# A change to a kernel

A Trainium2 kernel in Tile. Each change is traced through the code before it is run; then its result is given, and at the end why.

## The inputs

The reference program's inputs, by name, type and shape:

~~~text
r_user_embedding: float32 [1024, 128]
r_item_historical_embedding: float32 [1024, 100, 128]
r_item_embedding: float32 [1024, 128]
r_mask: int32 [1024, 100]
r_sequential_length: int32 [1024]
L0_rec_gru_Wih: float32 [384, 128]
L0_rec_gru_Whh: float32 [384, 128]
L0_rec_gru_bih: float32 [384]
L0_rec_gru_bhh: float32 [384]
L0_rec_att_W0: float32 [80, 512]
L0_rec_att_b0: float32 [80]
L0_rec_att_W1: float32 [40, 80]
L0_rec_att_b1: float32 [40]
L0_rec_att_W2: float32 [1, 40]
L0_rec_att_b2: float32 [1]
L0_rec_aug_Wr: float32 [128, 256]
L0_rec_aug_br: float32 [128]
L0_rec_aug_Wu: float32 [128, 256]
L0_rec_aug_bu: float32 [128]
L0_rec_aug_Wh: float32 [128, 256]
L0_rec_aug_bh: float32 [128]
L0_rec_ph_W0: float32 [200, 640]
L0_rec_ph_b0: float32 [200]
L0_rec_ph_W1: float32 [80, 200]
L0_rec_ph_b1: float32 [80]
L0_rec_ph_W2: float32 [1, 80]
L0_rec_ph_b2: float32 [1]
~~~

## The kernel

This version passes the check below. Parts that the changes do not touch are left out, as marked.

~~~python
from contextlib import ExitStack
import concourse.bass as bass
import concourse.tile as tile
from concourse import mybir
from concourse.bass import ts
from concourse.masks import make_identity
from concourse._compat import with_exitstack
F32 = mybir.dt.float32
BF16 = mybir.dt.bfloat16
I32 = mybir.dt.int32
U8 = mybir.dt.uint8
AF = mybir.ActivationFunctionType
ALU = mybir.AluOpType
AX = mybir.AxisListType
PSUM = bass.MemoryType.PSUM
DRAM = bass.MemoryType.DRAM
P = 128
B = 1024
T = 100
HB = 512
NH = B // HB
NG = B // P
GH = HB // P
R = 32
KH = HB // R
NK = B // R
A0, A1 = 80, 40
M0, M1 = 200, 80
MC = 100
QA, QB = (2, 3), (3, 2)
# ... lines 31 to 34 left out
SC = tuple(R * b + A1 - R for b in QB)
# ... lines 36 to 39 left out
ENDS = (*range(8, 89, 8), 92, 96, T)
G = 4
WHOLE = 2
READ = [G] * WHOLE + [2 * G] * ((T - WHOLE * G) // (2 * G))
READ += [T - sum(READ)] * (sum(READ) < T)
FIRST = [sum(READ[:q]) for q in range(len(READ))]
AHEAD = 2
GATHER = 70
EIGHTH, FALL, LEAST = 8, 41, 96
SPARE = (10, 40)
ROOM = [[EIGHTH * (HB + n) - FALL * t for t in range(T)] for n in SPARE]
WIDTHS = [
# ... lines 52 to 54 left out
def kernel_body(ctx: ExitStack, tc: tile.TileContext, a: dict, out: bass.AP):
    nc = tc.nc
    const = ctx.enter_context(tc.tile_pool(name="const", bufs=1))
    dram = ctx.enter_context(tc.tile_pool(name="dram", bufs=1, space=DRAM))
    keys_d = [
        dram.tile([B, n * P] if q < WHOLE else [NK * P, n * R], F32, name=f"keys_d{q}")
        for q, n in enumerate(READ)
    ]
    mask_d = dram.tile([T, B], BF16, name="mask_d")
    inv_d = dram.tile([B, 2], I32, name="inv_d")
    over_d = dram.tile([1, 1], I32, name="over_d")
    att_d = [dram.tile([T, HB], F32, name=f"att_d{i}") for i in range(NH)]
    pooled_d = dram.tile([B, P], F32, name="pooled_d")
    rlen_d = dram.tile([NG, P], F32, name="rlen_d")
    part_d = dram.tile([B, M0], F32, name="part_d")
    def load(name, shape, src=None, dt=F32):
        t = const.tile(shape, dt, name=name)
        nc.sync.dma_start(out=t, in_=a[name] if src is None else src)
        return t
    ident = const.tile([P, P], F32, name="ident")
    item = const.tile([P, B], F32, name="item")
    hist = const.tile([P, B], F32, name="hist")
    pooled = const.tile([P, NK, R], F32, name="pooled")
    idx = const.tile([P, GH, NH * 2], I32, name="idx")
    idx_k = const.tile([P, KH, NH], I32, name="idx_k")
    h3 = [const.tile([P, HB], F32, name=f"h3_{i}") for i in range(NH)]
    mid = ctx.enter_context(tc.tile_pool(name="mid", bufs=2))
    later = {}
    def gather(dst, src, g, i):
        nc.gpsimd.indirect_dma_start(
            out=dst,
            out_offset=None,
            in_=src,
            in_offset=bass.IndirectOffsetOnAxis(ap=idx[:, g, 2 * i : 2 * i + 1], axis=0),
        )
    rows = {}
    def load_rows(q, i, width, tiles):
        n = READ[q]
        if q < WHOLE:
            tag = "whole" if q else "once"
            r = rows[q, i] = tiles.tile([P, GH, n * P], F32, tag=tag, name="rows", bufs=NH)
            for g in range(GH):
                gather(r[:, g, :], keys_d[q], g, i)
                yield
            return
        r = rows[q, i] = tiles.tile([P, KH, n * R], F32, tag="rows", name="rows")
        for k in range(-(-width // R)):
            if later.get("pace") is not None:
                nc.gpsimd.tensor_copy(r[:, k, 0:1], later["pace"])
            nc.gpsimd.indirect_dma_start(
                out=r[:, k, :],
                out_offset=None,
                in_=keys_d[q],
                in_offset=bass.IndirectOffsetOnAxis(ap=idx_k[:, k, i : i + 1], axis=0),
            )
            yield
    def all_of(steps):
        for _ in steps:
            pass
    def gru_phase(pools):
        wih = const.tile([P, 3, P], F32, name="wih")
        nc.sync.dma_start(out=wih, in_=a["wih"])
        xp = pools.enter_context(tc.tile_pool(name="xp", bufs=8))
        x_first = xp.tile([P, HB], F32, name="x")
# ... lines 119 to 121 left out
        x_second = xp.tile([P, HB], F32, name="x")
        nc.sync.dma_start(out=x_second, in_=a["hist_x"][0][:, HB:])
        whh = load("whh", [P, 3, P])
        pre = pools.enter_context(tc.tile_pool(name="pre", bufs=1))
        brz = const.tile([P, 2], F32, name="brz")
        nc.vector.tensor_add(brz, bih[:, 0:2], bhh[:, 0:2])
        nc.gpsimd.memset(hist, 0.0)
        table = pre.tile([P, 1], F32, name="table")
        nc.scalar.activation(table, hist[:, 0:1], AF.Sigmoid)
        wk, wkq, wq, w12, bm = [], [], [], [], []
        for i in range(NH):
            for l, n in ((wk, "wk"), (wkq, "wkq"), (wq, "wq"), (w12, "w12_")):
                l.append(const.tile([P, P], F32, name=f"{n}{i}"))
                nc.gpsimd.memset(l[i], 0.0)
            bm.append(const.tile([P, 1], F32, name=f"bm{i}"))
            nc.gpsimd.memset(bm[i], 0.0)
        s_bs = []
        for j in range(2 * NH):
            s_bs.append(const.tile([P, HB], F32, name=f"s_b{j}"))
            nc.gpsimd.memset(s_bs[j], 0.0)
        q0 = pre.tile([P, B], F32, name="q0")
        hp = pools.enter_context(tc.tile_pool(name="hp", bufs=6))
        wp = pools.enter_context(tc.tile_pool(name="wp", bufs=2))
        sp = pools.enter_context(tc.tile_pool(name="sp", bufs=2))
        kp = pools.enter_context(tc.tile_pool(name="kp", bufs=8))
        ps = pools.enter_context(tc.tile_pool(name="ps", bufs=6, space=PSUM))
        pa = pools.enter_context(tc.tile_pool(name="pa", bufs=2, space=PSUM))
# ... lines 149 to 164 left out
        def item_part():
            for i in range(NH):
                pq = pa.tile([P, HB], F32, tag="a", name="pq")
                nc.tensor.matmul(
                    pq, lhsT=wq[i], rhs=item[:, ts(i, HB)], start=True, stop=True
                )
                nc.scalar.activation(q0[:, ts(i, HB)], pq, AF.Identity, bias=bm[i])
        def load_later():
            once = dict(tag="once")
            mask_ti = mid.tile([T, B], I32, name="mask_ti", **once)
            nc.sync.dma_start(out=mask_ti, in_=a["mask_ti"])
            yield
            mask_tb = mid.tile([T, B], BF16, name="mask_tb", **once)
# ... lines 178 to 180 left out
            on = pre.tile([P, NK, T], U8, name="on")
            later["on"] = on
            for i in reversed(range(NH)):
                mask_i = mid.tile([P, KH, T], I32, name="mask_i", **once)
# ... lines 185 to 193 left out
            len_i = pre.tile([P, NG], I32, name="len_i")
            nc.sync.dma_start(out=len_i, in_=a["len_i"].rearrange("(g p) -> p g", p=P))
            step_i = pre.tile([P, T], I32, name="step_i")
            nc.gpsimd.iota(step_i, pattern=[[1, T]], base=0, channel_multiplier=0)
            ids = pre.tile([P, NG, 2], I32, name="ids")
            nc.gpsimd.iota(ids[:, :, 0], pattern=[[P, NG]], base=0, channel_multiplier=1)
            rooms = []
            for n in SPARE:
                rooms.append(pre.tile([1, T], I32, name=f"room_i{n}"))
# ... lines 203 to 209 left out
            length = pre.tile([P, NG], F32, name="length")
            nc.scalar.copy(length, len_i)
            step = pre.tile([P, T], F32, name="step")
            nc.scalar.copy(step, step_i)
            own = pre.tile([P, NG], F32, name="own")
            nc.scalar.copy(own, ids[:, :, 0])
            room = []
            for n, room_i in zip(SPARE, rooms):
                room.append(pre.tile([1, T], F32, name=f"room{n}"))
                nc.scalar.copy(room[-1], room_i)
            yield
            alive = mid.tile([P, NG, T], F32, name="alive", **once)
# ... lines 222 to 227 left out
            ones = pre.tile([P, 1], F32, name="ones")
            nc.gpsimd.memset(ones, 1.0)
            rlen = pre.tile([P, NG], F32, name="rlen")
            nc.vector.reciprocal(rlen, length)
            nc.sync.dma_start(out=rlen_d.rearrange("g p -> p g"), in_=rlen)
            len_r = mid.tile([P, B], I32, name="len_r", **once)
            nc.sync.dma_start(out=len_r, in_=a["len_i"].partition_broadcast(P))
            yield
            count = ps.tile([1, T], F32, tag="g", name="count")
# ... lines 237 to 240 left out
            over = pre.tile([1, len(SPARE)], F32, name="over")
# ... lines 242 to 252 left out
            over_i = pre.tile([1, 1], I32, name="over_i")
# ... lines 254 to 256 left out
            order = mid.tile([P, B], F32, name="order", **once)
            nc.scalar.copy(order, len_r)
            yield
            row = mid.tile([P, B], F32, name="row", **once)
# ... lines 261 to 272 left out
            r3 = pre.tile([P, 1], F32, name="r3")
            quarter = pre.tile([P, 1], F32, name="quarter")
# ... lines 275 to 283 left out
            place = pre.tile([P, NG], F32, name="place")
# ... lines 285 to 292 left out
            rank = pre.tile([P, NG], F32, name="rank")
            rank_i = pre.tile([P, NG], I32, name="rank_i")
            for g in range(NG):
                above = mid.tile([P, B], F32, name="above", **once)
# ... lines 297 to 319 left out
            place_i = pre.tile([P, KH, NH, 2], I32, name="place_i")
            len_k = pre.tile([P, NK], I32, name="len_k")
# ... lines 322 to 332 left out
            last = pre.tile([P, NK], F32, name="last")
            nc.scalar.copy(last, len_k)
            column = pre.tile([P, R], F32, name="column")
            nc.vector.tensor_scalar(column, step[:, :R], quarter, None, ALU.add)
            yield
            used = pre.tile([P, NK, R], U8, name="used")
# ... lines 339 to 346 left out
            for n, shape in (
                ("wr", [P, 2, P]),
                ("wu", [P, 2, P]),
                ("wh", [P, 2, P]),
                ("br", [P, 1]),
                ("bu", [P, 1]),
                ("bh", [P, 1]),
                ("m0", [P, 5, M0]),
                ("c0", [MC, M0 // MC]),
                ("m1", [MC, M0 // MC, M1]),
                ("c1", [M1, 1]),
                ("m2", [M1, 1]),
            ):
                later[n] = load(n, shape)
                if len(shape) > 2:
                    yield
            later["c2"] = load("c2", [P, 1], a["c2"].rearrange("a b -> (a b)").partition_broadcast(P))
        class Half:
            def __init__(self, i):
                self.i = i
                self.cols = ts(i, HB)
                self.ks = ts(i, KH)
                self.h = {}
                self.mv = self.first = None
                self.todo = []
                self.x = {0: x_second if i else x_first}
                self.m = {}
                self.kt = {}
                self.s_bs = s_bs[i::NH]
            def load(self, t, again=False):
                if t or again:
                    x = xp.tile([P, HB], F32, name="x")
                    nc.sync.dma_start(out=x, in_=a["hist_x"][t][:, self.cols])
                    self.x[t] = x
            def load_mask(self, t):
                m = xp.tile([P, HB], BF16, name="m")
                nc.sync.dma_start(
                    out=m, in_=mask_d[t, self.cols].partition_broadcast(P)
                )
                self.m[t] = m
            def history(self, t):
                acc = hist[:, self.cols]
                x, m = self.x.pop(t), self.m.pop(t)
                d = wp.tile([P, HB], F32, tag="kw", name="xm")
                nc.gpsimd.tensor_mul(d, x, m)
                nc.gpsimd.tensor_add(acc, acc, d)
            def gru(self, t, after_gate, after_sum):
                x = self.x[t]
                h = self.h[t - 1] if t else hist[:, self.cols]
                hn = hp.tile([P, HB], F32, tag="h", name="hn")
                self.h[t] = hn
                def gate(g, parts):
                    p = ps.tile([P, HB], F32, tag="g", name=f"ps{g}")
                    for j, (w, v) in enumerate(parts):
                        nc.tensor.matmul(
                            p,
                            lhsT=w[:, g, :],
                            rhs=v,
                            start=(j == 0),
                            stop=(j == len(parts) - 1),
                        )
                    return p
                both = ((wih, x), (whh, h)) if t else ((wih, x),)
                pr = gate(0, both)
                r = wp.tile([P, HB], F32, tag="r", name="r")
                nc.scalar.activation(r, pr, AF.Sigmoid, bias=brz[:, 0:1])
                after_gate()
                if t:
                    ph = gate(2, ((whh, h),))
                pi = gate(2, ((wih, x),))
                pz = gate(1, both)
                u = wp.tile([P, HB], F32, tag="u", name="u")
                if t:
                    nc.vector.scalar_tensor_tensor(
                        out=u,
                        in0=ph,
                        scalar=bhh[:, 2:3],
                        in1=r,
                        op0=ALU.add,
                        op1=ALU.mult,
                    )
                else:
                    nc.vector.tensor_scalar_mul(u, r, bhh[:, 2:3])
                nc.vector.tensor_add(pi, pi, u)
                nc.scalar.activation(pi, pi, AF.Tanh, bias=bih[:, 2:3])
                nc.scalar.activation(pz, pz, AF.Sigmoid, bias=brz[:, 1:2])
                after_sum()
                d = wp.tile([P, HB], F32, tag="d", name="d")
# ... lines 435 to 437 left out
            def transpose(self, t):
                q, n = divmod(t, G)
                h = self.h.pop(t) if t < T - 1 else self.h[t]
                if n == 0:
                    self.kt[q] = kp.tile([P, KH, G, R], F32, name="kt")
                kt = self.kt[q]
                nc.vector.transpose(kt[:, :, n, :], h.rearrange("p (k r) -> p k r", r=R))
                if q < WHOLE:
                    to = keys_d[q][self.cols, :].rearrange(
                        "(k r) (n a c) -> n a r k c", r=R, n=G, c=R
                    )
                    for p in range(P // R):
                        nc.sync.dma_start(
                            out=to[n, p], in_=kt[p * R : (p + 1) * R, :, n, :]
                        )
                elif n == G - 1:
                    row, part = divmod(q - WHOLE, 2)
                    nc.sync.dma_start(
                        out=keys_d[WHOLE + row].rearrange("(k p) m -> p k m", p=P)[
                            :, self.ks, ts(part, G * R)
                        ],
                        in_=kt.rearrange("p k n c -> p k (n c)"),
                    )
            def product(self, t):
                h = self.h[t]
                kq = wp.tile([P, HB], F32, name="kq")
                nc.vector.tensor_mul(kq, h, item[:, self.cols])
                self.first = h, kq
            def pool(self, count, eng):
                while count and self.todo:
                    e, n, t = self.todo.pop(0)
                    count -= t is not None
                    acc = pooled[:, self.ks, :]
                    w = e[:, self.ks, n].unsqueeze(2).to_broadcast(acc.shape)
                    if t is None:
                        eng.tensor_mul(acc, acc, w)
                        continue
# ... lines 475 to 477 left out
                    else:
                        tag = "d" if eng is nc.vector else "kw"
                        d = wp.tile([P, KH, R], F32, tag=tag, name="kw")
                        eng.tensor_mul(d, k, w)
                        eng.tensor_add(acc, acc, d)
                    if t is not None and t % G == G - 1:
                        del self.kt[t // G]
            def load_features(self):
                self.rlen = xp.tile([P, HB], F32, tag="x", name="rlen")
                nc.sync.dma_start(
                    out=self.rlen,
                    in_=rlen_d.rearrange("g p -> (g p)")[self.cols].partition_broadcast(P),
                )
                self.user = xp.tile([P, HB], F32, tag="x", name="user")
                nc.sync.dma_start(out=self.user, in_=a["user"][:, self.cols])
            def cross_features(self):
                acc = hist[:, self.cols]
                nc.gpsimd.tensor_mul(acc, acc, self.rlen)
                self.cross = xp.tile([P, HB], F32, tag="x", name="cross")
                nc.gpsimd.tensor_mul(self.cross, item[:, self.cols], acc)
            def features(self, g):
                if g == 0:
                    self.part = kp.tile([P, GH, M0], F32, tag="kt", name="part")
                b = slice(self.i * HB + g * P, self.i * HB + (g + 1) * P)
                comb = (
                    self.user[:, ts(g, P)], item[:, b], hist[:, b], self.cross[:, ts(g, P)]
                )
                p = ps.tile([P, M0], F32, tag="g", name="pf")
                for c, v in enumerate(comb):
                    nc.tensor.matmul(
                        p,
                        lhsT=v,
                        rhs=later["m0"][:, c, :],
                        start=(c == 0),
                        stop=(c == len(comb) - 1),
                    )
                yield
                nc.scalar.copy(self.part[:, g, :], p)
                if g == GH - 1:
                    nc.sync.dma_start(
                        out=part_d[self.cols, :].rearrange("(g p) f -> p g f", p=P),
                        in_=self.part,
                    )
                yield
        halves = [Half(i) for i in range(NH)]
        left = {}
        def attend(t):
            p = left[t] = [pa.tile([P, HB], F32, tag="a", name="pm") for _ in halves]
            old = [half.mv if t else hist[:, half.cols] for half in halves]
            k_rows = slice(0 if t <= T else 2 * R, P)
            def pack(i, q, w, v, start, stop):
                s = ts(q, R)
                nc.tensor.matmul(p[i][s, :], lhsT=w[:, s], rhs=v, start=start, stop=stop)
            def first(i, q, j):
                if t < T:
                    w = (wk, wkq)[j][i]
                    pack(i, q, w, halves[i].first[j], j == 0 and q != QB[i], j == 1)
            def more(i, q):
                pack(i, q, w12[i][k_rows, :], old[i][k_rows, :], True, q == QA[i] or t >= T)
            for turn in range(2 * NH):
                i, j = divmod(turn, 2)
                for q in range(2):
                    first(i, q, j)
                if i == 0:
                    for q in range(2, P // R):
                        more((QA, QB)[j].index(q), q)
                else:
                    for q in range(2, P // R):
                        first(QB.index(q), q, j)
        blocks = [0, *ENDS]
        soft = {"stages": [], "exp": None, "j": 0}
        def take(t):
            if t < 0:
                return
            p = left.pop(t)
            rows = slice(0 if t < T else 2 * R, P)
            sums = []
            for half in halves:
                if t < T:
                    sums.append(wp.tile([P, HB], F32, name="f"))
                    nc.vector.tensor_add(sums[-1], p[half.i], q0[:, half.cols])
            for half in halves:
                half.mv = wp.tile([P, HB], F32, name="mv", bufs=4)
                to, of, bias = half.mv[rows, :], p[half.i][rows, :], bm[half.i][rows, :]
                if t < T:
                    nc.scalar.activation(to, sums[half.i], AF.Relu)
                elif half.i:
                    nc.vector.tensor_scalar(to, of, bias, 0.0, ALU.add, ALU.max)
                else:
                    nc.scalar.activation(to, of, AF.Relu, bias=bias)
            s, j = t - 2, soft["j"]
            if s < 0:
                return
            for half in halves:
                nc.sync.dma_start(
# ... lines 573 to 581 left out
        def softmax():
# ... lines 583 to 585 left out
            rows = n + (1 if j else 0)
            on = later["on"][:, :, b0:b1]
            top_old, den_old = soft.get("top"), soft.get("den")
            e = sp.tile([P, NK, 2 * G + 1], F32, name="e", bufs=3)
            top = sp.tile([P, NK], F32, name="top", bufs=3)
            den = sp.tile([P, NK], F32, name="den", bufs=3)
            soft.update(j=j + 1, top=top, den=den)
            def scores(i):
                ks = ts(i, KH)
                pt = pa.tile([P, KH, R], F32, tag="a", name="pt")
                nc.vector.transpose(
                    pt, s_bs[NH * (j % 2) + i].rearrange("p (k r) -> p k r", r=R)
                )
                nc.vector.tensor_mul(e[:, ks, :n], pt[:, :, :n], on[:, ks, :])
            def tops():
                scores(1)
                nc.vector.tensor_reduce(top, e[:, :, :n], AX.X, ALU.max)
                if j:
                    nc.vector.tensor_max(top, top, top_old)
                    nc.vector.tensor_sub(e[:, :, n], top_old, top)
                nc.vector.tensor_sub(
                    e[:, :, :n], e[:, :, :n], top.unsqueeze(2).to_broadcast([P, NK, n])
                )
                soft["exp"] = exponents
            def exponents():
                nc.scalar.activation(e[:, :, :rows], e[:, :, :rows], AF.Exp)
            def sums():
                nc.vector.tensor_mul(e[:, :, :n], e[:, :, :n], on)
                nc.vector.tensor_reduce(den, e[:, :, :n], AX.X, ALU.add)
                if j:
                    old = sp.tile([P, NK], F32, name="old")
# ... lines 617 to 620 left out
                for half in halves:
                    if j:
                        half.todo.append((e, n, None))
                    half.todo += [(e, t - b0, t) for t in range(b0, b1)]
            soft["stages"] += [lambda: scores(0), tops, sums]
        def stage(count=1):
            for _ in range(count):
                if soft["stages"]:
                    soft["stages"].pop(0)()
        def exponents():
            if soft["exp"] is not None:
                soft["exp"]()
                soft["exp"] = None
        def nothing():
            pass
        rest = load_later()
        early = [load_rows(0, i, HB, mid) for i in range(NH)]
        late, again = 6, 24
        for s in range(T):
# ... lines 640 to 643 left out
            def loads():
                for half in halves:
                    for m in range(1, AHEAD + 1) if s == 0 else (AHEAD,):
                        if s + m < T:
                            half.load(s + m)
                            if s + m >= late:
                                half.load_mask(s + m)
                    if s == T - AHEAD:
                        half.load_features()
                if more_history and due == 0:
                    halves[i].load(n, again=True)
                    halves[i].load_mask(n)
            def after_gate():
                if s:
                    take(s - 2)
                    for half in halves:
                        half.product(s - 1)
                loads()
            staged = None
            for half in halves:
                half.gru(
# ... lines 665 to 674 left out
            else:
                if not staged:
                    next(rest, None)
                if s == 1:
                    item_part()
                attend(s - 1)
            for half in halves:
                if s >= late:
                    half.history(s)
                else:
                    half.x.pop(s)
            for half in halves:
                if last:
                    half.cross_features()
                else:
                    half.pool(2 if len(half.todo) > 7 or s >= 92 else 1, nc.gpsimd)
                if s >= GATHER:
                    next(early[half.i], None)
            if more_history and due == 2:
                halves[i].history(n)
        all_of(rest)
        features = [half.features(g) for half in halves for g in range(GH)]
        def some(these):
            for f in these:
                next(f)
        take(T - 2)
        for half in halves:
            half.product(T - 1)
        attend(T - 1)
        stage()
        halves[0].pool(T, nc.gpsimd)
        for half in halves:
            half.transpose(T - 1)
# ... lines 708 to 711 left out
        some(features[1:2])
        halves[1].pool(1, nc.vector)
        take(T)
        some(features[1:2])
        attend(T + 1)
        some(features[2:6])
        halves[1].pool(1, nc.vector)
        take(T + 1)
        halves[1].pool(T, nc.vector)
        some(features[2:6])
        stage(2)
# ... lines 723 to 725 left out
        stage()
        att = [
            t.rearrange("p (k r) -> p k r", r=R)
            for t in s_bs[NH * (soft["j"] % 2) : NH * (soft["j"] % 2) + NH]
        ]
        for half in reversed(halves):
            nc.vector.tensor_mul(
                att[half.i],
                later["used"][:, half.ks, :],
                soft["den"][:, half.ks].unsqueeze(2).to_broadcast([P, KH, R]),
            )
        for half, eng in zip(reversed(halves), (nc.vector, nc.gpsimd)):
            half.pool(T, eng)
            nc.vector.tensor_mul(att[half.i], att[half.i], pooled[:, half.ks, :])
            to = pooled_d[half.cols, :].rearrange("(k r) (p c) -> p r k c", r=R, c=R)
            for p in range(P // R):
                nc.sync.dma_start(out=to[p], in_=att[half.i][p * R : (p + 1) * R])
    def augru_phase(pools, widths):
        wp = pools.enter_context(tc.tile_pool(name="wp3", bufs=3))
        sp = pools.enter_context(tc.tile_pool(name="sp3", bufs=2))
        kp = pools.enter_context(tc.tile_pool(name="kp3", bufs=4))
        ps = pools.enter_context(tc.tile_pool(name="ps3", bufs=6, space=PSUM))
        pa = pools.enter_context(tc.tile_pool(name="pa3", bufs=2, space=PSUM))
        wr, wu, wh = later["wr"], later["wu"], later["wh"]
        keys, att, opened = {}, {}, {}
        later["pace"] = None
        def first_step(i):
            k = keys.pop((0, i))
            gates = []
            for n, f in (("u", AF.Sigmoid), ("h", AF.Tanh)):
                p = ps.tile([P, HB], F32, tag="g", name=f"p{n}")
                nc.tensor.matmul(p, lhsT=later["w" + n][:, 1, :], rhs=k, start=True, stop=True)
                gate = sp.tile([P, HB], F32, name=f"first_{n}")
                nc.scalar.activation(gate, p, f, bias=later["b" + n])
                gates.append(gate)
            return gates
        def sort_weights(i):
            r = wp.tile([P, GH, P], F32, name="att_r", bufs=2)
            p = pa.tile([P, HB], F32, tag="a", name="pw")
            for g in range(GH):
                gather(r[:, g, :], pooled_d, g, i)
                nc.tensor.transpose(p[:, ts(g, P)], r[:, g, :], ident)
            rows_t = wp.tile([P, HB], F32, name="att_t", bufs=2)
            nc.vector.tensor_copy(rows_t, p)
            nc.sync.dma_start(out=att_d[i], in_=rows_t[:T, :])
            first = pa.tile([P, HB], F32, tag="a", name="first")
            nc.tensor.matmul(
                first,
                lhsT=ident[:, 0:1].to_broadcast([P, P]),
                rhs=rows_t,
                start=True,
                stop=True,
            )
            nc.scalar.copy(h3[i], first)
        def load_att(t, i):
            w = widths[t]
            at = wp.tile([P, HB], F32, name="at", bufs=6)
            nc.sync.dma_start(
                out=at[:, :w], in_=att_d[i][t, :w].partition_broadcast(P)
            )
            att[t, i] = at
        def load_key(t, i):
            q = max(j for j, first in enumerate(FIRST) if first <= t)
            w, n, r = widths[t], t - FIRST[q], rows[q, i]
            k = wp.tile([P, HB], F32, name="k3", bufs=6)
            if q < WHOLE:
                pool, tag = (ps, "g") if t < 2 else (pa, "a")
                p = pool.tile([P, HB], F32, tag=tag, name="pk3")
                for g in range(-(-w // P)):
                    nc.tensor.transpose(p[:, ts(g, P)], r[:, g, ts(n, P)], ident)
                nc.scalar.copy(k[:, :w], p[:, :w])
            else:
                w = -(-w // R)
                nc.vector.transpose(
                    k.rearrange("p (k r) -> p k r", r=R)[:, :w, :], r[:, :w, ts(n, R)]
                )
            keys[t, i] = k
        def open_gates(t, i):
            k = keys.pop((t, i))[:, : widths[t]]
            for m, name in ((wr, "pr"), (wu, "pu"), (wh, "ph")):
                p = opened[t, i, name] = ps.tile([P, HB], F32, tag="g", name=name)[:, : widths[t]]
                nc.tensor.matmul(p, lhsT=m[:, 1, :], rhs=k, start=True, stop=False)
        def step(t, i):
            w = widths[t]
            at, h = att.pop((t, i))[:, :w], h3[i][:, :w]
            k = keys.pop((t, i))[:, :w] if (t, i) in keys else None
            def gate(m, v, name):
                p = opened.pop((t, i, name), None)
                if p is None:
                    p = ps.tile([P, HB], F32, tag="g", name=name)[:, :w]
                    nc.tensor.matmul(p, lhsT=m[:, 1, :], rhs=k, start=True, stop=False)
                nc.tensor.matmul(p, lhsT=m[:, 0, :], rhs=v, start=False, stop=True)
                return p
            pr = gate(wr, h, "pr")
            r = wp.tile([P, HB], F32, name="r3")[:, :w]
            nc.scalar.activation(pr, pr, AF.Sigmoid, bias=later["br"])
            nc.vector.tensor_mul(r, h, pr)
            pu = gate(wu, h, "pu")
            nc.scalar.activation(pu, pu, AF.Sigmoid, bias=later["bu"])
            u = wp.tile([P, HB], F32, name="u3")[:, :w]
            nc.vector.tensor_mul(u, pu, at)
            later["pace"] = u[:, 0:1]
            ph = gate(wh, r, "ph")
            nc.scalar.activation(ph, ph, AF.Tanh, bias=later["bh"])
            nc.vector.tensor_sub(ph, ph, h)
            nc.vector.tensor_mul(ph, u, ph)
            nc.vector.tensor_add(h, h, ph)
        def predict(g, i):
            m0, m1 = later["m0"], later["m1"]
            part = sp.tile([P, M0], F32, name="part3")
            gather(part, part_d, g, i)
            f0 = sp.tile([MC, M0 // MC, P], F32, name="f0")
            for j in range(M0 // MC):
                p0 = pa.tile([MC, P], F32, tag="a", name="p0")
                nc.tensor.matmul(
                    p0, lhsT=part[:, ts(j, MC)], rhs=ident, start=True, stop=False
                )
                nc.tensor.matmul(
                    p0,
                    lhsT=m0[:, 4, ts(j, MC)],
                    rhs=h3[i][:, ts(g, P)],
                    start=False,
                    stop=True,
                )
                nc.scalar.activation(
                    f0[:, j, :], p0, AF.Sigmoid, bias=later["c0"][:, j : j + 1]
                )
            p1 = pa.tile([M1, P], F32, tag="a", name="p1")
            for j in range(M0 // MC):
                nc.tensor.matmul(
                    p1,
                    lhsT=m1[:, j, :],
                    rhs=f0[:, j, :],
                    start=(j == 0),
                    stop=(j == M0 // MC - 1),
                )
            f1 = sp.tile([M1, P], F32, name="f1")
            nc.scalar.activation(f1, p1, AF.Sigmoid, bias=later["c1"])
            p2 = pa.tile([P, 1], F32, tag="a", name="p2")
            nc.tensor.matmul(p2, lhsT=f1, rhs=later["m2"], start=True, stop=True)
            y = sp.tile([P, 1], F32, name="y")
            nc.scalar.activation(y, p2, AF.Sigmoid, bias=later["c2"])
            nc.gpsimd.indirect_dma_start(
                out=out.rearrange("(b o) -> b o", o=1),
                out_offset=bass.IndirectOffsetOnAxis(ap=idx[:, g, 2 * i : 2 * i + 1], axis=0),
                in_=y,
                in_offset=None,
            )
        def gathers(q):
            for i in range(NH):
                yield from load_rows(q, i, widths[FIRST[q]], kp)
        def spread(q):
            n = NH * -(-widths[FIRST[q]] // R)
            slots = NH * ((FIRST[q] - FIRST[q - 1] if q > 2 else FIRST[q]) - 2)
            done = [-(-j * n // slots) for j in range(slots + 1)]
            return [b - a for a, b in zip(done, done[1:])]
        with tc.manual_schedule(engines={mybir.EngineType.PE, mybir.EngineType.Activation}):
            for i in range(NH):
                load_key(0, i)
            gates = [first_step(i) for i in range(NH)]
            for i in range(NH):
                load_key(1, i)
            for i in range(NH):
                open_gates(1, i)
            for i in range(NH):
                sort_weights(i)
        all_of(gathers(1))
        ahead, due = gathers(2), spread(2)
        for i in range(NH):
            load_att(1, i)
        for t in range(T):
            if t in FIRST[2:-1]:
                all_of(ahead)
                ahead, due = gathers(FIRST.index(t) + 1), spread(FIRST.index(t) + 1)
            for i in range(NH):
                if t + 2 < T:
                    load_att(t + 2, i)
                if t:
                    step(t, i)
                else:
                    pu, ph = gates[i]
                    u = wp.tile([P, HB], F32, name="u3")
                    nc.vector.tensor_mul(u, pu, h3[i])
                    nc.vector.tensor_mul(h3[i], u, ph)
                for _ in range(due.pop(0) if due else 0):
                    next(ahead, None)
                if 1 < t + 1 < T:
                    load_key(t + 1, i)
            left = widths[t + 1] if t + 1 < T else 0
            for g in range(GH):
                if left <= g * P < widths[t]:
                    for i in range(NH):
                        predict(g, i)
    with ExitStack() as pools, tc.manual_schedule():
        gru_phase(pools)
    def augru(widths):
        with ExitStack() as pools:
            augru_phase(pools, widths)
    over = nc.values_load(over_d, min_val=0, max_val=len(SPARE))
    with tc.If(over < 1) as fits:
        augru(WIDTHS[0])
    with fits.Else():
        with tc.If(over < 2) as fits:
            augru(WIDTHS[1])
        with fits.Else():
            augru(WIDTHS[2])
def _laid_out(np, r):
    def blocks(w, k):
        return w.reshape(w.shape[0], k, -1).transpose(2, 1, 0)
    def gates(w):
        return w.reshape(3, P, P).transpose(2, 0, 1)
    w = {k[len("L0_rec_") :]: v for k, v in r.items() if k.startswith("L0_rec_")}
    d = {
# ... lines 939 to 943 left out
        "len_i": r["r_sequential_length"],
        "wih": gates(w["gru_Wih"]),
        "whh": gates(w["gru_Whh"]),
        "bih": w["gru_bih"].reshape(3, P).T,
        "bhh": w["gru_bhh"].reshape(3, P).T,
# ... lines 949 to 953 left out
        "b2": w["att_b2"],
        "wr": blocks(w["aug_Wr"], 2),
        "wu": blocks(w["aug_Wu"], 2),
        "wh": blocks(w["aug_Wh"], 2),
        "br": w["aug_br"].reshape(P, 1),
        "bu": w["aug_bu"].reshape(P, 1),
        "bh": w["aug_bh"].reshape(P, 1),
        "m0": blocks(w["ph_W0"], 5),
        "c0": w["ph_b0"].reshape(M0 // MC, MC).T,
        "m1": blocks(w["ph_W1"], M0 // MC),
        "c1": w["ph_b1"].reshape(M1, 1),
        "m2": w["ph_W2"].T,
        "c2": w["ph_b2"].reshape(1, 1),
    }
    return {k: np.ascontiguousarray(v) for k, v in d.items()}
def kernel(**inputs):
    import numpy as _np
    import concourse.bacc as _bacc
    import concourse.tile as _tile
    from concourse import mybir as _mybir
    from concourse.bass_utils import run_bass_kernel_spmd as _run
    nc = _bacc.Bacc("TRN2", target_bir_lowering=False, num_devices=1)
    arrays, args = {}, {}
    laid = _laid_out(_np, {k: _np.asarray(v) for k, v in inputs.items()})
    for name, v in laid.items():
        arrays[f"in_{name}"] = v
        args[name] = nc.dram_tensor(
            f"in_{name}", v.shape, _mybir.dt.from_np(v.dtype), kind="ExternalInput"
        ).ap()
    out = nc.dram_tensor("out_0", (B,), F32, kind="ExternalOutput").ap()
    with _tile.TileContext(nc) as tc:
        kernel_body(tc, args, out)
    r = _run(nc, [arrays], core_ids=[0])
    return r.results[0]["out_0"]
~~~

## The check

Each version is built for the chip and then run in the instruction-level simulator with its race detector on. The run must end, and the outputs must be finite and agree with the reference within bounds. A version can fail by a data race, a semaphore race, a deadlock, NaN or inf, wrong values, a read of memory that it has not written, or a refusal by the build. The simulator fills memory that was never written with NaN and refuses most reads of bytes that still belong to an earlier tile. Tile gives a tile its slot at its first write; tiles of one tag take their slots in the order in which the code first writes them, while other ready work may be reordered; a deadlock over slots is found when the kernel is built.

## Change 1, to the kernel above

~~~diff
--- before.py
+++ after.py
@@ -744,26 +744,31 @@
         wp = pools.enter_context(tc.tile_pool(name="wp3", bufs=3))
         sp = pools.enter_context(tc.tile_pool(name="sp3", bufs=2))
         kp = pools.enter_context(tc.tile_pool(name="kp3", bufs=4))
-        ps = pools.enter_context(tc.tile_pool(name="ps3", bufs=6, space=PSUM))
-        pa = pools.enter_context(tc.tile_pool(name="pa3", bufs=2, space=PSUM))
+        ps = pools.enter_context(tc.tile_pool(name="ps3", bufs=7, space=PSUM))
+        pa = pools.enter_context(tc.tile_pool(name="pa3", bufs=1, space=PSUM))
         wr, wu, wh = later["wr"], later["wu"], later["wh"]
-        keys, att, opened = {}, {}, {}
+        keys, att, opened, resets, states = {}, {}, {}, {}, {}
         later["pace"] = None
+        def bank(name):
+            return ps.tile([P, HB], F32, tag="g", name=name)
         def first_step(i):
             k = keys.pop((0, i))
             gates = []
             for n, f in (("u", AF.Sigmoid), ("h", AF.Tanh)):
-                p = ps.tile([P, HB], F32, tag="g", name=f"p{n}")
+                p = bank(f"p{n}")
                 nc.tensor.matmul(p, lhsT=later["w" + n][:, 1, :], rhs=k, start=True, stop=True)
                 gate = sp.tile([P, HB], F32, name=f"first_{n}")
                 nc.scalar.activation(gate, p, f, bias=later["b" + n])
                 gates.append(gate)
             return gates
-        def sort_weights(i):
+        def gather_weights(i):
             r = wp.tile([P, GH, P], F32, name="att_r", bufs=2)
-            p = pa.tile([P, HB], F32, tag="a", name="pw")
             for g in range(GH):
                 gather(r[:, g, :], pooled_d, g, i)
+            return r
+        def sort_weights(i, r, gates):
+            p = bank("pw") if i else pa.tile([P, HB], F32, tag="a", name="pw")
+            for g in range(GH):
                 nc.tensor.transpose(p[:, ts(g, P)], r[:, g, :], ident)
             rows_t = wp.tile([P, HB], F32, name="att_t", bufs=2)
             nc.vector.tensor_copy(rows_t, p)
@@ -776,7 +781,11 @@
                 start=True,
                 stop=True,
             )
-            nc.scalar.copy(h3[i], first)
+            u, h = gates
+            nc.vector.tensor_mul(first, first, u)
+            nc.vector.tensor_mul(h3[i], first, h)
+            for t in (1, 2):
+                load_att(t, i)
         def load_att(t, i):
             w = widths[t]
             at = wp.tile([P, HB], F32, name="at", bufs=6)
@@ -787,10 +796,9 @@
         def load_key(t, i):
             q = max(j for j, first in enumerate(FIRST) if first <= t)
             w, n, r = widths[t], t - FIRST[q], rows[q, i]
-            k = wp.tile([P, HB], F32, name="k3", bufs=6)
+            k = wp.tile([P, HB], F32, name="k3", bufs=4)
             if q < WHOLE:
-                pool, tag = (ps, "g") if t < 2 else (pa, "a")
-                p = pool.tile([P, HB], F32, tag=tag, name="pk3")
+                p = bank("pk3") if t < 2 else pa.tile([P, HB], F32, tag="a", name="pk3")
                 for g in range(-(-w // P)):
                     nc.tensor.transpose(p[:, ts(g, P)], r[:, g, ts(n, P)], ident)
                 nc.scalar.copy(k[:, :w], p[:, :w])
@@ -802,67 +810,91 @@
             keys[t, i] = k
         def open_gates(t, i):
             k = keys.pop((t, i))[:, : widths[t]]
-            for m, name in ((wr, "pr"), (wu, "pu"), (wh, "ph")):
-                p = opened[t, i, name] = ps.tile([P, HB], F32, tag="g", name=name)[:, : widths[t]]
+            for m, name in ((wr, "pr"), (wh, "ph"), (wu, "pu")):
+                p = opened[t, i, name] = bank(name)[:, : widths[t]]
                 nc.tensor.matmul(p, lhsT=m[:, 1, :], rhs=k, start=True, stop=False)
-        def step(t, i):
-            w = widths[t]
-            at, h = att.pop((t, i))[:, :w], h3[i][:, :w]
-            k = keys.pop((t, i))[:, :w] if (t, i) in keys else None
-            def gate(m, v, name):
-                p = opened.pop((t, i, name), None)
-                if p is None:
-                    p = ps.tile([P, HB], F32, tag="g", name=name)[:, :w]
-                    nc.tensor.matmul(p, lhsT=m[:, 1, :], rhs=k, start=True, stop=False)
-                nc.tensor.matmul(p, lhsT=m[:, 0, :], rhs=v, start=False, stop=True)
-                return p
-            pr = gate(wr, h, "pr")
+        def close_gate(t, i, name, m, v):
+            p = opened.pop((t, i, name))
+            nc.tensor.matmul(p, lhsT=m[:, 0, :], rhs=v, start=False, stop=True)
+            return p
+        def open_state(t, i):
+            r, u, rest = resets.pop((t, i))
+            ph = close_gate(t, i, "ph", wh, r)
+            c = wp.tile([P, HB], F32, name="c3")[:, : widths[t]]
+            nc.scalar.activation(c, ph, AF.Tanh, bias=later["bh"])
+            states[i] = u, c, rest, h3[i][:, : widths[t]]
+        def half_step(t, i):
+            w, h = widths[t], h3[i][:, : widths[t]]
+            before, after = ((t - 1, 1), (t, 1)) if i == 0 else ((t, 0), (t + 1, 0))
+            if before in resets:
+                open_state(*before)
+            pr = close_gate(t, i, "pr", wr, h)
+            pu = close_gate(t, i, "pu", wu, h)
+            nc.scalar.activation(pr, pr, AF.Sigmoid, bias=later["br"])
+            nc.scalar.activation(pu, pu, AF.Sigmoid, bias=later["bu"])
+            state = states.pop(1 - i, None)
+            if state is not None:
+                nc.vector.tensor_mul(state[0], state[0], state[1])
             r = wp.tile([P, HB], F32, name="r3")[:, :w]
-            nc.scalar.activation(pr, pr, AF.Sigmoid, bias=later["br"])
             nc.vector.tensor_mul(r, h, pr)
-            pu = gate(wu, h, "pu")
-            nc.scalar.activation(pu, pu, AF.Sigmoid, bias=later["bu"])
-            u = wp.tile([P, HB], F32, name="u3")[:, :w]
-            nc.vector.tensor_mul(u, pu, at)
-            later["pace"] = u[:, 0:1]
-            ph = gate(wh, r, "ph")
-            nc.scalar.activation(ph, ph, AF.Tanh, bias=later["bh"])
-            nc.vector.tensor_sub(ph, ph, h)
-            nc.vector.tensor_mul(ph, u, ph)
-            nc.vector.tensor_add(h, h, ph)
-        def predict(g, i):
+            if state is not None:
+                nc.vector.tensor_sub(state[3], state[0], state[2])
+            if t == 1 and i == 0:
+                sort_weights(1, sorted_rows[1], gates[1])
+            nc.vector.tensor_mul(pu, pu, att.pop((t, i))[:, :w])
+            rest = wp.tile([P, HB], F32, name="rest")[:, :w]
+            nc.vector.scalar_tensor_tensor(
+                out=rest, in0=pu, scalar=1.0, in1=h, op0=ALU.subtract, op1=ALU.mult
+            )
+            later["pace"] = rest[:, 0:1]
+            resets[t, i] = r, pu, rest
+            if after[0] < T and (*after, "pr") not in opened:
+                open_gates(*after)
+            if t + 2 < T:
+                load_att(t + 2, i)
+            if t + 1 < T:
+                load_key(t + 1, i)
+        def last_state(i):
+            u, c, rest, h = states.pop(i)
+            nc.vector.tensor_mul(u, u, c)
+            nc.vector.tensor_sub(h, u, rest)
+        def predict(g, i, pool, tag):
             m0, m1 = later["m0"], later["m1"]
             part = sp.tile([P, M0], F32, name="part3")
             gather(part, part_d, g, i)
-            f0 = sp.tile([MC, M0 // MC, P], F32, name="f0")
-            for j in range(M0 // MC):
-                p0 = pa.tile([MC, P], F32, tag="a", name="p0")
+            yield
+            n = M0 // MC
+            f0 = sp.tile([MC, n, P], F32, name="f0")
+            p0 = pool.tile([P, HB], F32, tag=tag, name="p0")[:MC, : n * P]
+            for j in range(n):
                 nc.tensor.matmul(
-                    p0, lhsT=part[:, ts(j, MC)], rhs=ident, start=True, stop=False
+                    p0[:, ts(j, P)], lhsT=part[:, ts(j, MC)], rhs=ident, start=True, stop=False
                 )
                 nc.tensor.matmul(
-                    p0,
+                    p0[:, ts(j, P)],
                     lhsT=m0[:, 4, ts(j, MC)],
                     rhs=h3[i][:, ts(g, P)],
                     start=False,
                     stop=True,
                 )
+            yield
+            for j in range(n):
                 nc.scalar.activation(
-                    f0[:, j, :], p0, AF.Sigmoid, bias=later["c0"][:, j : j + 1]
-                )
-            p1 = pa.tile([M1, P], F32, tag="a", name="p1")
-            for j in range(M0 // MC):
+                    f0[:, j, :], p0[:, ts(j, P)], AF.Sigmoid, bias=later["c0"][:, j : j + 1]
+                )
+            yield
+            p1 = pool.tile([P, HB], F32, tag=tag, name="p1")[:M1, :P]
+            for j in range(n):
                 nc.tensor.matmul(
-                    p1,
-                    lhsT=m1[:, j, :],
-                    rhs=f0[:, j, :],
-                    start=(j == 0),
-                    stop=(j == M0 // MC - 1),
-                )
+                    p1, lhsT=m1[:, j, :], rhs=f0[:, j, :], start=(j == 0), stop=(j == n - 1)
+                )
+            yield
             f1 = sp.tile([M1, P], F32, name="f1")
             nc.scalar.activation(f1, p1, AF.Sigmoid, bias=later["c1"])
-            p2 = pa.tile([P, 1], F32, tag="a", name="p2")
+            yield
+            p2 = pool.tile([P, HB], F32, tag=tag, name="p2")[:, 0:1]
             nc.tensor.matmul(p2, lhsT=f1, rhs=later["m2"], start=True, stop=True)
+            yield
             y = sp.tile([P, 1], F32, name="y")
             nc.scalar.activation(y, p2, AF.Sigmoid, bias=later["c2"])
             nc.gpsimd.indirect_dma_start(
@@ -876,50 +908,59 @@
                 yield from load_rows(q, i, widths[FIRST[q]], kp)
         def spread(q):
             n = NH * -(-widths[FIRST[q]] // R)
-            slots = NH * ((FIRST[q] - FIRST[q - 1] if q > 2 else FIRST[q]) - 2)
+            slots = NH * (FIRST[q] - (FIRST[q - 1] if q > 2 else 1) - 2)
             done = [-(-j * n // slots) for j in range(slots + 1)]
             return [b - a for a, b in zip(done, done[1:])]
-        with tc.manual_schedule(engines={mybir.EngineType.PE, mybir.EngineType.Activation}):
-            for i in range(NH):
-                load_key(0, i)
-            gates = [first_step(i) for i in range(NH)]
-            for i in range(NH):
-                load_key(1, i)
-            for i in range(NH):
-                open_gates(1, i)
-            for i in range(NH):
-                sort_weights(i)
+        sorted_rows = [gather_weights(i) for i in range(NH)]
+        for i in range(NH):
+            load_key(0, i)
+        gates = [first_step(i) for i in range(NH)]
+        for i in range(NH):
+            load_key(1, i)
+        for i in range(NH):
+            open_gates(1, i)
+        sort_weights(0, sorted_rows[0], gates[0])
         all_of(gathers(1))
         ahead, due = gathers(2), spread(2)
-        for i in range(NH):
-            load_att(1, i)
-        for t in range(T):
+        jobs, final = [], []
+        for t in range(1, T):
             if t in FIRST[2:-1]:
                 all_of(ahead)
                 ahead, due = gathers(FIRST.index(t) + 1), spread(FIRST.index(t) + 1)
             for i in range(NH):
-                if t + 2 < T:
-                    load_att(t + 2, i)
-                if t:
-                    step(t, i)
-                else:
-                    pu, ph = gates[i]
-                    u = wp.tile([P, HB], F32, name="u3")
-                    nc.vector.tensor_mul(u, pu, h3[i])
-                    nc.vector.tensor_mul(h3[i], u, ph)
+                half_step(t, i)
                 for _ in range(due.pop(0) if due else 0):
                     next(ahead, None)
-                if 1 < t + 1 < T:
-                    load_key(t + 1, i)
+                if jobs:
+                    try:
+                        next(jobs[0])
+                    except StopIteration:
+                        jobs.pop(0)
             left = widths[t + 1] if t + 1 < T else 0
-            for g in range(GH):
+            for g in range(1, GH):
                 if left <= g * P < widths[t]:
-                    for i in range(NH):
-                        predict(g, i)
+                    jobs += [predict(g, i, pa, "a") for i in range(NH)]
+            if t == T - G:
+                final = [predict(0, i, ps, "g") for i in range(NH)]
+                for job in final:
+                    next(job)
+        for job in jobs:
+            all_of(job)
+        open_state(T - 1, 1)
+        next(final[0])
+        last_state(1)
+        next(final[0])
+        next(final[1])
+        while final:
+            for job in list(final):
+                try:
+                    next(job)
+                except StopIteration:
+                    final.remove(job)
     with ExitStack() as pools, tc.manual_schedule():
         gru_phase(pools)
     def augru(widths):
-        with ExitStack() as pools:
+        with ExitStack() as pools, tc.manual_schedule():
             augru_phase(pools, widths)
     over = nc.values_load(over_d, min_val=0, max_val=len(SPARE))
     with tc.If(over < 1) as fits:
~~~

### Trace

1. Hunks in order.
- Pools: `ps3` 6→7 banks, `pa3` 2→1; new dicts `resets`, `states`; helper `bank` (tag "g").
- `gather_weights` is split from `sort_weights`; `pw` is in `pa` for i=0 and in `ps` for i=1.
- `sort_weights` computes step 0 into `h3[i]` on VectorE and loads `att` for t=1,2.
- `load_key`: `k3` bufs 6→4; `pk3` in `ps` for t<2, else `pa`.
- `step` becomes `open_gates`, `close_gate`, `open_state`, `half_step`, `last_state`; new tags `c3`, `rest`; `u3` is gone.
- `predict` becomes a generator; `p0` packs two groups in one bank; `part3`, `f0`, `f1`, `y` stay in `sp3` (bufs=2).
- `spread` slots change; the driver gains `jobs` and `final`; all of `augru` goes under `tc.manual_schedule()`.

2. Arithmetic. The old update is h + u(c−h). New: `rest` = (u−1)·h, `state[0]` = u·c, h = u·c − rest = h + u(c−h). Step 0 gives first·u·h as before. The values agree.

3. Operands. The Trainium skill, "PSUM — Partial Sum Buffer", allows VectorE one PSUM tensor input. `first*u`, `first*h`, `pu*at`, `(pu−1)*h`, `state[0]*c` and `state[0]−rest` each pair one PSUM operand with an SBUF one. `later["pace"] = rest[:, 0:1]` is SBUF, so GpSimd may read it. Banks total 7+1=8. SBUF gains 3+3 tiles and loses 3+2, a net 2 KiB per partition.

4. Who writes `h3` before each read?
- `h3[0]`: `sort_weights(0)`, ahead of the loop.
- `h3[1]`: `sort_weights(1)`, inside `half_step(1,0)` and so ahead of `half_step(1,1)`.
- `half_step(t,1)` opens and pops `states[0]`, finishing `h3[0]` for step t. `half_step(t+1,0)` finishes `h3[1]` for step t.
- At t=99, `h3[0]` closes in `half_step(99,1)` and `h3[1]` only in `last_state(1)`. `final[1]` runs its `p0` matmuls after that line.

5. Keys and weights. Key (t,1) is loaded in `half_step(t−1,1)` and popped by `open_gates` in `half_step(t,0)`. Key (t+1,0) is loaded in `half_step(t,0)` and popped in `half_step(t,1)`. At most two of four `k3` slots are live in the loop. For `at`: (1,0),(2,0),(1,1),(2,1), then one pop per load, within 6 slots.

6. Tag "g", 7 banks. Does the prologue overrun? The two `open_gates(1,i)` hold 6 and `bank("pw")` takes the seventh, freed by `tensor_copy(rows_t, p)`. In `half_step(1,1)`: Tanh frees `ph(1,0)`, `tensor_mul(r,h,pr)` frees `pr(1,1)`, and `tensor_sub` frees `pu(1,0)`. Two banks are held when `open_gates(2,0)` asks for three, making 5. t=50 is the same. After t=99, `ph` and `pu` (99,1) plus the final tiles stay below 7.

7. Tag "a", one bank. `pw`(0) is freed by its copy before `first`, which needs `rows_t` anyway. `first`(1) waits for `tensor_mul(h3[0], first, h)`, earlier on VectorE. FIRST = 0,4,8,16,…, so `pk3` uses `pa` for t=2..7. Only `jobs[0]` advances, and each of `p0`, `p1`, `p2` is read before the next is written. ROOM first falls to 8·384 at 4176−41t ≤ 3072, t=27, well past the `pk3` uses.

8. Packed `p0`. Group j=0 (start, stop) ends before group j=1 starts. The same skill page states that a first matmul clears the bits, not the data, and that matmuls complete in program order. Columns 0..127 therefore keep their sum.

9. Gathers. `spread(2)` has slots = 2·(8−1−2) = 10 half steps, t=1..5. `all_of(ahead)` at t=8 drains the rest. Tag "rows" holds two tiles of q and two of q+1 in 4 slots, and the last `load_key` on q−1 precedes the first gather of q+1.

10. Tag `part3`, 2 slots. At `t == T - G` = 96, `next(job)` on both `final` generators runs `gather(part, part_d, g, i)`, which takes both slots. Their only readers are the `p0` matmuls at `next(final[0])` and `next(final[1])`, traced after `for job in jobs: all_of(job)`. Can a job need a third slot in between?
- The lines forming WIDTHS are left out. From ROOM, g=1 drops out at 4176−41t ≤ 1024 (t≈77) and 4416−41t ≤ 1024 (t≈83).
- A job takes 7 calls, so two jobs take 7 steps and end near t=90. The first two branches have no job left at t=96.

11. Third branch. `augru(WIDTHS[2])` is taken when `over` is 2, meaning both rooms are exceeded. The sorted half then has no printed bound below HB=512, so a correct fallback must keep groups g≥1 alive to the end.
- At t=99, `left` = 0 and `0 <= g*P < widths[99]` holds for g=1,2,3, which appends six jobs.
- `all_of(job)` on the first one gathers into a third `part3` tile. It needs a slot held by `final[0]` or `final[1]`.
- Those slots are released by TensorE matmuls that stand after this job's `p0` matmuls in code order, and the job's matmuls need the gather.
- The new `tc.manual_schedule()` around `augru_phase` now covers this tail. Its use in this kernel, with hand-interleaved generators, is to hold each engine to the written order.
- The cycle is: job gather → slot → `final[0]` matmul → job matmul (TensorE order) → job gather.
- All three branches are traced inside `tc.If`/`Else`, and a deadlock over slots is found when the kernel is built, whichever branch the data would choose.
- In the old code each `predict` gathered and consumed `part3` in one piece, so no slot was held across another call.

12. Same branch, second fault. The jobs for i=1 read `h3[1]` in `all_of(job)`, before `open_state(T - 1, 1)` and `last_state(1)`. They would miss step 99 and could give wrong values. This shows only if that branch runs, and only past the cycle of step 11.

13. Weighing. Steps 2 to 10 close for the two narrow branches. The `part3` cycle in the widest branch is met first, at build time, and holds whenever `widths[99]` exceeds 128 and TensorE keeps its written order. The stale `h3[1]` read ranks below it, since it depends on the data. A pass would need a narrow tail in `WIDTHS[2]`, which a fallback can hardly have, or a reordered TensorE queue. The forecast is a deadlock over slots.

Verdict before the run: it deadlocks (chance of passing: 14 in 100).

### Result

The version deadlocked.

~~~text
DeadlockException: Deadlock detected!
Tile part3_29365 (needed by I-29368, InstDMACopy from kernel.py::84) is waiting for a slot of tag 'part3' (without tag= or offset=, a tile's tag is its name) of pool 'sp3' (bufs=2); all of that tag's slots are held by part3_29231, part3_29235.
If the tiles on a line above must be live at the same time, raise bufs= for their tag or give some of them another tag.
  line 1025, in kernel: with _tile.TileContext(nc) as tc:
~~~

## Trying a fix

Step 11 found this: in the message `part3_29365` is the late job's tile, and `part3_29231` and `part3_29235` are those of `final`. Draining `jobs` after `final` frees both slots, and also cures the stale `h3[1]` of step 12, which a separate tag would leave.

~~~diff
--- before.py
+++ after.py
@@ -945,6 +945,4 @@
                 for job in final:
                     next(job)
-        for job in jobs:
-            all_of(job)
         open_state(T - 1, 1)
         next(final[0])
@@ -958,4 +956,6 @@
                 except StopIteration:
                     final.remove(job)
+        for job in jobs:
+            all_of(job)
     with ExitStack() as pools, tc.manual_schedule():
         gru_phase(pools)
~~~

Both `final` generators issue their `p0` matmuls before any job left over gathers, so each `part3` slot comes free without a TensorE matmul that stands later. `last_state(1)` precedes the drain, so every late job reads the finished state. No memory is added. The remaining risk is a job still unfinished at t=96 in a branch whose left-out widths differ from the traced ones, or another fault that the stopped build hid. Chance of passing: 84 in 100.

The patched version passed the check.

The run confirms that the two edits together remove the deadlock; the patched version was not run on a chip. The patch cures the fault for the check. It writes the leftover jobs behind `final` instead of ahead of it. A separate tag for the `part3` tiles of `final`, with the drain moved just behind `last_state(1)`, is another place to mend. Whether the stale read gave wrong values was not run.

## Why change 1 failed

The rule comes from the code and the message: a slot stays held until the readers of its tile have run, so those readers must not stand behind an instruction that waits for the slot, itself or through its inputs, on an engine that keeps its written order. Before the change each `predict` gathered and consumed `part` within one call, so no slot was parked.

The stale read has its own rule: a job may be written only after the update of the state that it reads.

On a chip. The build stops while the instructions are being ordered, so no program exists and nothing reaches a chip.

The trace in hindsight. Steps 10 and 11 decided it: both slots are taken at t=96 and read only after `all_of(job)`.

Step 11 rested on guesses about the left-out WIDTHS and about `tc.manual_schedule()`. The message settles that another `part3` tile is needed while both slots are held, and the deadlock fits a kept TensorE order; it names neither the branch nor a count of six jobs. Steps 7 and 10 took widths from ROOM; t=27, t≈77 and t≈83 recount correctly, but the link to WIDTHS is unseen.

The second fault, in step 12, is absent from the patched version for jobs drained after the loop, since they now follow `last_state(1)`.

To carry over. When a generator is started early and parked after its first write, count the tiles of its tag that stay live until their readers are traced. Check every branch built, the widest included, for another tile of that tag written in between against `bufs`.
